# A change to a kernel

A Trainium2 kernel in raw Bass. Each change is traced through the code before it is run; then its result is given, and at the end why.

## The inputs

The reference program's inputs, by name, type and shape:

~~~text
L0_attn_x: float32 [32, 256, 128]
L0_attn_norm_gamma: float32 [128]
L0_attn_norm_beta: float32 [128]
L0_attn_in_w: float32 [128, 768]
L0_attn_in_b: float32 [768]
L0_attn_conv_w: float32 [256, 1, 3]
L0_attn_conv_b: float32 [256]
L0_attn_A_log: float32 [256, 64]
L0_attn_B_p: float32 [256, 64]
L0_attn_C_p: float32 [256, 64]
L0_attn_D_p: float32 [256]
L0_attn_out_w: float32 [256, 128]
L0_attn_out_b: float32 [128]
L0_ffn_gate_w: float32 [16, 128]
L0_ffn_Wg: float32 [16, 256, 128]
L0_ffn_Wu: float32 [16, 256, 128]
L0_ffn_Wd: float32 [16, 128, 256]
L0_ffn_Ws_g: float32 [256, 128]
L0_ffn_Ws_u: float32 [256, 128]
L0_ffn_Ws_d: float32 [128, 256]
L1_attn_qkv_w: float32 [128, 384]
L1_attn_qkv_b: float32 [384]
L1_attn_gate_w: float32 [128, 128]
L1_attn_gate_b: float32 [128]
L1_attn_ln_g: float32 [128]
L1_attn_ln_b: float32 [128]
L1_ffn_gate_w: float32 [128, 8]
L1_ffn_gate_b: float32 [8]
L1_ffn_w1: float32 [8, 128, 512]
L1_ffn_b1: float32 [8, 512]
L1_ffn_w2: float32 [8, 512, 128]
L1_ffn_b2: float32 [8, 128]
L1_ffn_ws1: float32 [128, 512]
L1_ffn_bs1: float32 [512]
L1_ffn_ws2: float32 [512, 128]
L1_ffn_bs2: float32 [128]
L2_attn_W_dq: float32 [128, 32]
L2_attn_W_uq: float32 [32, 128]
L2_attn_W_dkv: float32 [128, 32]
L2_attn_W_uk: float32 [32, 128]
L2_attn_W_uv: float32 [32, 128]
L2_attn_W_o: float32 [128, 128]
L2_ffn_base_W: float32 [128, 128]
L2_ffn_base_b: float32 [128]
L2_ffn_shared_A: float32 [16, 128]
L2_ffn_shared_B: float32 [128, 16]
L2_ffn_routed_A: float32 [6, 16, 128]
L2_ffn_routed_B: float32 [6, 128, 16]
L2_ffn_router_W: float32 [6, 128]
L2_ffn_router_b: float32 [6]
L3_attn_W_in: float32 [128, 128]
L3_attn_b_in: float32 [128]
L3_attn_W_out: float32 [128, 128]
L3_attn_b_out: float32 [128]
L3_attn_decay: float32 []
L3_attn_mix: float32 []
L3_ffn_in_proj_w: float32 [384, 128]
L3_ffn_in_proj_b: float32 [384]
L3_ffn_out_proj_w: float32 [128, 128]
L3_ffn_out_proj_b: float32 [128]
L3_ffn_ln1_g: float32 [128]
L3_ffn_ln1_b: float32 [128]
L3_ffn_ln2_g: float32 [128]
L3_ffn_ln2_b: float32 [128]
L3_ffn_w_group: float32 [128, 4]
L3_ffn_b_group: float32 [4]
L3_ffn_w_expert: float32 [4, 128, 2]
L3_ffn_b_expert: float32 [4, 2]
L3_ffn_w1: float32 [8, 128, 256]
L3_ffn_b1: float32 [8, 256]
L3_ffn_w2: float32 [8, 256, 128]
L3_ffn_b2: float32 [8, 128]
~~~

## The kernel

This version passes the check below. Parts that the changes do not touch are left out, as marked.

~~~python
from contextlib import ExitStack, contextmanager
import concourse.bass as bass
from concourse import mybir
from concourse.alu_op_type import AluOpType as ALU
ACT = mybir.ActivationFunctionType
AX = mybir.AxisListType.X
F32 = mybir.dt.float32
BF16 = mybir.dt.bfloat16
I32 = mybir.dt.int32
ds = bass.ds
P = 128
NB, SEQ, D = 32, 256, 128
TPB = SEQ // P
NT = NB * TPB
UT = 4
U = UT * P
# ... lines 17 to 19 left out
CB = INNER // P
# ... lines 21 to 23 left out
E3, F3, G3 = 8, 256, 4
NH, HD = 16, 8
# ... lines 26 to 55 left out
    def sem(self):
        if self.held is None:
            self.held = self.semaphores.take(self)
        return self.held[0]
    def raises(self, steps):
        return self.per * steps
    def now(self, i, k):
        return self.sem, i * self.per + (self.held[1] + k)
    def last(self, i, k):
        return self.sem, i * self.per + (self.held[1] + k - self.per)
# ... lines 66 to 84 left out
class SlotSignal(Signal):
    def __init__(self, semaphores, name, per, u, of):
        super().__init__(semaphores, name, per)
        self.u, self.of = u, of
    def raises(self, steps):
        return self.per * len(range(self.u, steps, self.of))
# ... lines 91 to 97 left out
            def _(sp):
                for s in self.free:
                    sp.sem_inc(s, CREDIT)
# ... lines 101 to 113 left out
def build(nc, x_in, pack_in, maskb_in, w0_in, w1_in, w3_in, out, ktab, ychan, q_stack, k_stack, ones_rows, v_ones,
          m_parts, xs1, xs3, ys):
    ctx = ExitStack()
    with ctx:
        pool = Semaphores(nc, ctx, 48)
        def sem(name):
            return ctx.enter_context(nc.semaphore(name))
        def sig(name, per):
            return Signal(pool, name, per)
        def sb(name, shape, dt=F32, stack=ctx):
            return stack.enter_context(nc.sbuf_tensor(name, shape, dt))
        def bank(name, stack, n=1):
            return stack.enter_context(nc.psum_tensor(name, [P, n, 512], F32))
        x_res = sb("x_res", [P, NT, D])
# ... lines 128 to 135 left out
        def c(name, lo=0, n=None, rows=P):
            o, w = OFF[name]
            return pack[0:rows, o + lo:o + (w if n is None else lo + n)]
# ... lines 139 to 145 stand in the diff
        peed = sem("peed")
        filled = sem("filled")
# ... lines 148 to 153 left out
        n_chain, n_act, n_pe, n_filled, n_scattered = [0], [0], [0], [0], [0]
# ... lines 155 to 157 left out
        def every_row(name):
            return spread[:, SPREAD[name], :]
        def link(dve, ins):
            n_chain[0] += 1
            ins.then_inc(chained, 1)
            dve.wait_ge(chained, n_chain[0])
# ... lines 164 to 226 left out
        projections = {t: (Front(t, 1), dict(
            {k: sig(f"{t}_{k}", n) for k, n in (("kept", 1), ("pr", 2), ("hi", 2), ("r1", 2),
                                               ("mid", 2), ("lo", 2), ("v", 1), ("vc", 1))},
            stored=[SlotSignal(pool, f"{t}_stored{j}", 96, j, 3) for j in range(3)],
            v_stored=[SlotSignal(pool, f"{t}_v_stored{j}", 16, j, 3) for j in range(3)])) for t in ("p2", "p3")}
        attns = {t: dict(
            {k: sig(f"{t}_{k}", n) for k, n in (
# ... lines 234 to 240 stand in the diff
            @block.sync
            def _(sp):
                sp.dma_start(pack[:, :], pack_in).then_inc(loaded, 16)
                sp.wait_ge(loaded, 16)
            @block.vector
            def _(dve):
                link(dve, dve.memset(epsc[:, :], EPS))
# ... lines 248 to 251 left out
        def stats(src, twice=False):
            with nc.Block() as block:
# ... lines 254 to 281 left out
                def _(act):
                    act.wait_ge(chained, k0 + 8)
                    act.activation(rstd[:, :], tmpa[:, :], ACT.Sqrt).then_inc(acted, 1)
                    if twice:
                        act.wait_ge(chained, k0 + 8 + 5 + 4)
                        act.activation(rstd2[:, :], tmpa[:, :], ACT.Sqrt).then_inc(acted, 1)
        def norm_tiles(dve, done, dst, src, first, n, r, ready_to_write, extra=None):
# ... lines 289 to 304 left out
        with ExitStack() as st:
# ... lines 306 to 314 left out
            k_zero = sb("k_zero", [P, CB, P], stack=st)
# ... lines 316 to 321 left out
            with nc.Block() as block:
# ... lines 323 to 355 left out
                def _(pe):
                    pe.transpose(ps_t[:, 0, 0:P], c("alog"), ident).then_inc(k_turned, 1)
                    pe.wait_ge(chained, c0 + 1)
# ... lines 359 to 362 left out
                    pe.wait_ge(chained, c0 + 5 + CB)
# ... lines 364 to 402 left out
                def _(sp):
# ... lines 404 to 407 left out
                    sp.dma_start(ktab.rearrange("(b p) l -> p b l", p=P)[:, :, 0:P], k_zero[:, :, :]).then_inc(kready, 16)
                    sp.dma_start(ones_rows.rearrange("r h t -> (r h) t"), k_ones[:, :]).then_inc(filled, 16)
# ... lines 410 to 417 left out
        stats(x_res, twice=True)
        with ExitStack() as st_u:
            u_all = sb("u_all", [P, TPB, NB, INNER], stack=st_u)
            with ExitStack() as st:
# ... lines 422 to 424 left out
                up = [sb(f"a_up{j}", [P, CB, 2, SEQ + 2], stack=st) for j in range(S)]
# ... lines 426 to 430 left out
                with pool.loop_block(NU) as block:
                    ch0 = n_chain[0] + S
                    @block.vector
                    def _(dve):
# ... lines 435 to 438 left out
                        def keep(n, j, r):
                            for b in range(CB):
                                dve.wait_ge(*a_tr.now(n, b + 1))
                                dst = u_all[:, :, ds(n * 2, 2), b * P:(b + 1) * P]
# ... lines 443 to 462 left out
                    def _(pe):
                        pe.wait_ge(chained, ch0)
                        def turn(n, j, r):
                            turn_tiles(pe, fr_a.tps, ps_t[:, 0, :], nrm, UT, fr_a.nrm.now(n, 1), fr_a.hT.last(n, 1))
                        def project(n, j, r):
                            pe.wait_ge(*fr_a.hT.now(n, 1))
                            for b in range(CB):
                                pe.wait_ge(*a_up.last(n, b + 1))
                                pe.matmul(ps_u[:, b, :], c("inw", b * P, P), hT[j][:, :], start=True, stop=True
                                          ).then_inc(a_proj.sem, 1)
# ... lines 473 to 483 left out
                    def _(act):
                        act.wait_ge(chained, ch0)
                        def keep(n, j, r):
# ... lines 487 to 504 left out
            with ExitStack() as st:
                GC = 8
                QUADS = GC // 4
                STRIP = 32
                SLOTS = 4
# ... lines 510 to 514 left out
                with pool.loop_block(STEPS) as block:
                    k_zero = n_chain[0] + SLOTS
                    @block.sync
                    def _(sp):
                        sp.wait_ge(chained, k_zero)
# ... lines 520 to 531 left out
                    def _(dve):
                        for j in range(SLOTS):
                            link(dve, dve.memset(tz[j][:, :, 0:P - STRIP], 0.0))
                        with dve.Fori(0, STEPS) as i:
                            def stage(j):
                                dve.wait_ge(*b_mm.last(i, QUADS * (j + 1)))
                                dve.tensor_copy(us[j][:, :, :, :].rearrange("p h c b -> p h b c"),
                                                u_all[:, :, :, ds((i * SLOTS + j) * GC, GC)]).then_inc(b_st.sem, 1)
# ... lines 540 to 547 left out
                    def _(pe):
                        with pe.Fori(0, STEPS) as i:
                            for j in range(SLOTS):
# ... lines 551 to 555 left out
                                else:
                                    pe.wait_ge(*b_ev.last(i, j + SLOTS - 1))
                                    pe.wait_ge(*b_ea.last(i, j + SLOTS - 1))
# ... lines 559 to 568 left out
                    def _(act):
                        with act.Fori(0, STEPS) as i:
                            for j in range(SLOTS):
# ... lines 572 to 576 left out
                                dst = ychan[ds((i * SLOTS + j) * GC, GC)].rearrange("(q g) b t -> (g b) q t", g=4)
                                act.dma_start(dst, ysb[j][:, :, :]).then_inc(b_out[j].sem, 16)
        with ExitStack() as st:
# ... lines 580 to 591 left out
            with pool.loop_block(NU) as block:
                k_set = n_chain[0] + 2
                @block.sync
                def _(sp):
                    def load(n, j, r):
                        sp.wait_ge(*c_y.ago(n, CB, S))
                        for b in range(CB):
                            src = ychan[b * P:(b + 1) * P, ds(n * 2, 2), :]
                            sp.dma_start(yT[j][:, b, :].rearrange("p (b t) -> p b t", b=2), src
                                         ).then_inc(c_load[j].sem, 16)
                    staggered(sp, NU, S, (0, load))
# ... lines 603 to 629 left out
                def _(gp):
                    def biased(n, j, r):
                        gp.wait_ge(*c_grown.now(n, 1))
                        xs = x_res[:, ds(n * UT, UT), :]
                        gp.tensor_tensor(xs, xs, every_row("outb").unsqueeze(1).to_broadcast([P, UT, D]), ALU.add
                                         ).then_inc(c_biased.sem, 1)
                    staggered(gp, NU, S, (0, biased))
                @block.tensor
                def _(pe):
                    def turn(n, j, r):
                        turn_tiles(pe, fr_c.tps, ps_t[:, 0, :], nrm, UT, fr_c.nrm.now(n, 1), fr_c.hT.last(n, 1))
                    def project(n, j, r):
                        pe.wait_ge(*fr_c.hT.now(n, 1))
                        for b in range(CB):
                            pe.wait_ge(*c_z.last(n, b + 1))
                            pe.matmul(ps_v[:, b, :], c("inw", (CB + b) * P, P), hT[j][:, :], start=True, stop=True)
                            pe.matmul(ps_g[:, b, :], c("inw", (2 * CB + b) * P, P), hT[j][:, :],
                                      start=True, stop=True).then_inc(c_proj.sem, 1)
                    def project_out(n, j, r):
                        pe.wait_ge(*c_z.now(n, CB))
                        pe.wait_ge(*c_x.ago(n, 1, S))
                        for t in range(UT):
                            dst = ps_o[:, j, t * P:(t + 1) * P]
# ... lines 653 to 658 left out
                def _(act):
                    def keep(n, j, r):
# ... lines 661 to 679 left out
                    act.wait_ge(chained, k_set)
                    staggered(act, NU, S, (1, gated), (0, keep), (1, grown))
        def route(tag, src, weights, bias, n_out, logits, h_all=None, affine=None, fetch=None):
            fr, lg, kept, aff, put = routes[tag]
            S = 3
            with ExitStack() as st:
# ... lines 686 to 689 left out
                with pool.loop_block(NU) as block:
                    if fetch is not None:
                        @block.sync
                        def _(sp):
                            w, w_in = fetch
                            for e in range(w.shape[1]):
                                n_filled[0] += 16
                                sp.dma_start(w[:, e, :], w_in[e]).then_inc(filled, 16)
                            sp.wait_ge(filled, n_filled[0])
                    @block.vector
                    def _(dve):
# ... lines 701 to 714 left out
                        def keep(n, j, r):
                            dve.wait_ge(*lg.now(n, 1))
# ... lines 717 to 724 left out
                    def _(pe):
                        def turn(n, j, r):
                            turn_tiles(pe, fr.tps, ps_t[:, j, :], nrm[j], UT, fr.nrm.now(n, 1), fr.hT.ago(n, 1, S))
                        def project(n, j, r):
                            pe.wait_ge(*fr.hT.now(n, 1))
                            pe.wait_ge(*kept.ago(n, 1, S))
                            for t in range(UT):
                                ins = pe.matmul(ps_l[:, j, t * n_out:(t + 1) * n_out], hT[j][:, t * P:(t + 1) * P], weights,
                                                start=True, stop=True)
                            ins.then_inc(lg.sem, 1)
                        staggered(pe, NU, S, (2, project), (0, turn))
                    @block.scalar
                    def _(act):
                        def keep(n, j, r):
                            act.wait_ge(*fr.tps.now(n, 1))
                            act.wait_ge(*lg.ago(n, 1, S))
# ... lines 741 to 743 left out
                            if affine is not None:
                                act.activation(src[:, ds(n * UT, UT), :], nrm[j][:, :, :], ACT.Copy).then_inc(put.sem, 1)
# ... lines 746 to 755 left out
        with ExitStack() as st_d:
# ... lines 757 to 759 left out
            with ExitStack() as st:
# ... lines 761 to 770 left out
                with nc.Block() as block:
# ... lines 772 to 803 left out
                    def _(act):
                        act.wait_ge(chained, k0 + 3)
                        act.activation(score[:, :, :], score[:, :, :], ACT.Exp).then_inc(acted, 1)
                    @block.tensor
                    def _(pe):
                        pe.wait_ge(chained, k_lin)
# ... lines 810 to 814 left out
                        pe.wait_ge(chained, k_rows)
# ... lines 816 to 854 left out
                        def _(act):
                            with act.Fori(0, NB // S) as i:
                                for j in range(S):
                                    act.wait_ge(*g_mm.now(i, j + 1))
                                    act.activation(xg[:, :, ds(i * S + j, 1), :].rearrange("p e o s -> p e (o s)"),
                                                   ps_x[:, j, :].rearrange("p (e s) -> p e s", e=E0),
                                                   ACT.Copy).then_inc(g_x.sem, 1)
# ... lines 862 to 871 left out
                        def _(sp):
                            with sp.Fori(0, E0 // 2) as i:
                                for j in range(2):
                                    sp.wait_ge(*x_o.last(i, 2 * j + 2))
                                    sp.dma_start(w0[j][:, :], w0_in[ds(i * 2 + j, 1)].rearrange("o p w -> p (o w)")
                                                 ).then_inc(x_w[j].sem, 16)
# ... lines 878 to 1049 left out
        stats(x_res, twice=True)
        with ExitStack() as st:
# ... lines 1052 to 1066 left out
            with pool.loop_block(NB) as block:
                k_set = n_chain[0] + 1 + S
                @block.vector
                def _(dve):
# ... lines 1071 to 1085 left out
                    def negative(b, j, r):
                        dve.wait_ge(*l_k.now(b, 1))
                        dve.wait_ge(*l_qk.ago(b, 1, S))
                        dve.tensor_scalar(low[j][:, :, :], qk[j][:, :, :], 0.0, None, ALU.min).then_inc(l_low.sem, 1)
# ... lines 1090 to 1116 left out
                def _(pe):
                    pe.wait_ge(chained, k_set)
                    def turn(b, j, r):
                        turn_tiles(pe, fr_l.tps, ps_t[:, 0, :], nrm[j], TPB, fr_l.nrm.now(b, 1), fr_l.hT.last(b, 1))
                    def project(b, j, r):
# ... lines 1122 to 1129 left out
                        for t in range(TPB):
                            dst = ps_v[:, 0, t * D:(t + 1) * D]
# ... lines 1132 to 1150 left out
                def _(gp):
                    for n, (choices, _) in enumerate(rows_of):
                        gp.memset(pad[n][:, :, 0:D + 1], 0.0)
                        ins = gp.memset(pad[n][:, :, D + 1:D + 2], float(spare_of(choices)))
                    ins.then_inc(padded, 1)
# ... lines 1156 to 1165 left out
                def _(act):
                    act.wait_ge(chained, k_set)
                    def keep(b, j, r):
# ... lines 1169 to 1189 left out
        def sorted_experts(tag, sel, weight, src, xs, w, w_in, f_dim, func, normed=None):
# ... lines 1191 to 1198 left out
            with ExitStack() as st:
# ... lines 1200 to 1204 left out
                with ExitStack() as sta:
# ... lines 1206 to 1217 left out
                    with nc.Block() as block:
# ... lines 1219 to 1221 left out
                            def _(sp):
                                sp.dma_start(ws[:, :], w_in[n_exp]).then_inc(gb[4], 16)
# ... lines 1224 to 1266 left out
                        def _(pe):
                            pe.wait_ge(chained, k0 + 1)
                            flat = both[:, :, :].rearrange("p t e -> p (t e)")
                            pe.matmul(ps_c[:, 0, :], c("tri_st", 0, P), flat, start=True, stop=True)
                            pe.matmul(ps_c[:, 1, :], c("ones"), flat, start=True, stop=True).then_inc(peed, 1)
                steps = NU // 2
                per = NT * choices // steps
                with ExitStack() as sts:
# ... lines 1275 to 1291 left out
                    with pool.loop_block(steps) as block:
# ... lines 1293 to 1362 left out
                        if normed is not None:
                            @block.tensor
                            def _(pe):
# ... lines 1366 to 1374 left out
                                def project(i, j):
                                    pe.wait_ge(*kept_o[j].last(i, 1))
                                    pe.wait_ge(*acted_h[j].now(i, nf))
                                    for f in range(nf):
                                        ins = pe.matmul(ps_o[:, j, :], ws[:, f_dim + f * D:f_dim + (f + 1) * D],
                                                        hs[j][:, f, :], start=(f == 0), stop=(f == nf - 1))
                                    ins.then_inc(outs[j].sem, 1)
# ... lines 1382 to 1401 left out
                with ExitStack() as ste:
# ... lines 1403 to 1428 left out
                    with pool.loop_block(n_tiles) as block:
                        @block.sync
                        def _(sp):
                            def load(n, g):
                                sp.dma_start(xt[:, 2 * g:2 * g + 2, :],
                                             xs[ds(n * P, 2 * P), :].rearrange("(t p) w -> p t w", p=P)
                                             ).then_inc(e_load[g].sem, 16)
# ... lines 1436 to 1544 left out
                    def _(sp):
                        with sp.Fori(0, steps) as i:
                            for j in range(S):
                                sp.wait_ge(*adds[j].last(i, choices))
                                for k in range(choices):
                                    sp.dma_start(got[j][:, k], of_choice[k][:, ds((i * S + j) * CT, CT), :]
                                                 ).then_inc(loads[j].sem, 16)
# ... lines 1552 to 1573 left out
        with ExitStack() as st1:
# ... lines 1575 to 1577 left out
            lg = sb("lg1", [P, NT, E1], stack=st1)
            w = sb("w1", [P, E1, wide(F1)], stack=st1)
            route("m1", x_res, c("gate1"), c("gate1b"), E1, lg, h_all, fetch=(w, w1_in))
            with ExitStack() as st:
                t1 = sb("m1_t", [P, NT], stack=st)
                with nc.Block() as block:
# ... lines 1584 to 1596 left out
                    def _(act):
                        act.wait_ge(chained, k0 + 12)
                        act.activation(m2[:, :], m2[:, :], ACT.Exp).then_inc(acted, 1)
            sorted_experts("e1", (s1[:, :, :], s2[:, :, :]), (m1[:, :], m2[:, :]), x_res, xs1, w, w1_in, F1, ACT.Gelu,
                           normed=(h_all, x_res))
# ... lines 1602 to 1608 stand in the diff
                PARTS = 6 * 16
                nrm = [sb(f"{tag}_nrm{j}", [P, UT, P], stack=st) for j in range(S)]
                hT = [sb(f"{tag}_hT{j}", [P, U], stack=st) for j in range(S)]
                parts = [sb(f"{tag}_parts{j}", [P, 2, 3, U], BF16, stack=st) for j in range(S)]
                rest = [sb(f"{tag}_rest{j}", [P, 2, U], stack=st) for j in range(S)]
                v1 = [sb(f"{tag}_v{j}", [P, UT, NH, HD + 1], stack=st) for j in range(S)]
# ... lines 1615 to 1617 left out
                with pool.loop_block(NU) as block:
                    k_set = n_chain[0] + S
                    @block.vector
                    def _(dve):
# ... lines 1622 to 1637 left out
                        def split_on(n, j, r):
# ... lines 1639 to 1643 left out
                            dve.wait_ge(*s["v_stored"][j].last(r, 16))
                            to, got = v1[j][:, :, :, 0:HD], ps_v[:, 0, :].rearrange("p (t h e) -> p t h e", t=UT, h=NH)
                            if w["bv"] is None:
                                ins = dve.tensor_copy(to, got)
                            else:
                                bv = w["bv"].rearrange("p (h e) -> p h e", h=NH).unsqueeze(1).to_broadcast([P, UT, NH, HD])
# ... lines 1650 to 1655 stand in the diff
                            def kept(n, j, r):
                                gp.wait_ge(*fr.nrm.now(n, 1))
                                gp.tensor_tensor(keep[0][:, ds(n * UT, UT), :], nrm[j][:, :, :],
                                                 keep[1].unsqueeze(1).to_broadcast([P, UT, D]), ALU.add
                                                 ).then_inc(s["kept"].sem, 1)
                            staggered(gp, NU, S, (0, kept))
                    @block.tensor
                    def _(pe):
                        def turn(n, j, r):
                            turn_tiles(pe, fr.tps, ps_t[:, 0, :], nrm[j], UT, fr.nrm.now(n, 1), fr.hT.last(n, 1))
                        def project(n, j, r):
# ... lines 1667 to 1672 left out
                            for t in range(UT):
                                dst = ps_v[:, 0, t * D:(t + 1) * D]
# ... lines 1675 to 1678 left out
                    def _(act):
# ... lines 1680 to 1683 left out
                        def first_part(n, j, r):
                            for m in range(2):
                                act.wait_ge(*s["pr"].now(n, m + 1))
                                act.wait_ge(*s["stored"][j].last(r, PARTS))
# ... lines 1688 to 1698 left out
                    def _(sp):
                        sp.wait_ge(chained, k_set)
                        def store(n, j, r):
                            sp.wait_ge(*s["lo"].now(n, 2))
                            row = 0
                            for i in range(3):
                                to = [d.rearrange("h e a t -> (h e) a t")[:, row:row + 3 - i, ds(n * U, U)]
                                      for d in (q_stack, k_stack)]
                                sp.dma_start(to[0], parts[j][:, 0, 0:3 - i, :]).then_inc(s["stored"][j].sem, 16)
                                sp.dma_start(to[1], parts[j][:, 1, i:i + 1, :].to_broadcast([P, 3 - i, U])
                                             ).then_inc(s["stored"][j].sem, 16)
                                row += 3 - i
                            sp.wait_ge(*s["vc"].now(n, 1))
# ... lines 1712 to 1737 stand in the diff
                mrest = sb(f"{tag}_mrest", [NH, SEQ], stack=st)
                pt = [sb(f"{tag}_pt{n}", [P, HG, TPB, SEQ], stack=st) for n in range(2)]
                sums = [sb(f"{tag}_sums{n}", [P, SEQ], stack=st) for n in range(2)]
# ... lines 1741 to 1749 stand in the diff
                ps_s = bank(f"{tag}_ps_s", st)
                ps_m = bank(f"{tag}_ps_m", st)
                def run(eng, step):
                    for b in range(-2, 1):
                        step(b, b % SLOTS, b // SLOTS, first=True, turn=b >= -1, body=b >= 0, tail=False)
                    with eng.Fori(0, (NB - 4) // SLOTS) as i:
                        for v in range(1, SLOTS + 1):
                            step(i * SLOTS + v, v % SLOTS, i + v // SLOTS, first=True, turn=True, body=True, tail=True)
                    for b in range(NB - 3, NB + 1):
                        step(b, b % SLOTS, b // SLOTS, first=b + 2 < NB, turn=b + 1 < NB, body=b < NB, tail=True)
# ... lines 1760 to 1807 stand in the diff
                                dve.wait_ge(*at("nm", b, 0))
                            sv = ps_1[:, h % 2, :].rearrange("p (q k) -> p q k", q=TPB)
                            if causal:
# ... lines 1811 to 1814 left out
                        def norm(b, g):
# ... lines 1816 to 1818 left out
                            dve.reciprocal(rec[:, :, :], tv[:, :, :, HD]).then_inc(s["rec"].sem, 1)
# ... lines 1820 to 1825 left out
                        def step(b, u, r, first, turn, body, tail):
# ... lines 1827 to 1846 left out
                            if first:
                                dve.wait_ge(*at("mx", b + 2, NH))
# ... lines 1849 to 1853 left out
                    def _(gp):
                        def step(b, u, r, first, turn, body, tail):
                            if turn:
                                gp.wait_ge(*at("mmid", b + 1, 1))
                                gp.tensor_tensor(mpart[:, 2, :], mrest[:, :], mpart[:, 1, :], ALU.subtract
                                                 ).then_inc(s["mlo"].sem, 1)
                        run(gp, step)
# ... lines 1861 to 1870 stand in the diff
                                o = ps_1[:, h % 2, q * SEQ:q * SEQ + nk]
                                ins = pe.matmul(o, sq[u][:, h, q * P:(q + 1) * P], sk[u][:, h, 0:nk],
                                                start=True, stop=not causal)
                                if causal:
                                    ins = pe.matmul(o[:, q * P:nk], mskb[:, 0:P], mskb[:, P:2 * P],
                                                    start=False, stop=True)
                            ins.then_inc(s["s1"].sem, 1)
                        def scores(b, u, h):
# ... lines 1879 to 1881 left out
                            for t in range(TPB):
                                q0 = t * P if causal else 0
                                o = ps_2[:, h % 3, t * SEQ:(t + 1) * SEQ]
                                ins = pe.matmul(o[:, q0:], sk[u][:, h, t * P:(t + 1) * P], sq[u][:, h, q0:],
                                                start=True, stop=not causal)
                                if causal:
                                    ins = pe.matmul(o[:, q0:q0 + P], mskb[:, 0:P], mskb[:, 2 * P:3 * P],
                                                    start=False, stop=True)
                            ins.then_inc(s["s2"].sem, 1)
                        def weigh(b, u, g):
                            pe.wait_ge(*at("ex", b, HG * (g + 1)))
                            pe.wait_ge(*at("ev", b, g))
                            for t in range(TPB):
                                q0 = t * P if causal else 0
                                for j in range(HG):
                                    o = ps_o[32 * j:32 * j + VW, 0, q0:SEQ]
                                    ins = pe.matmul(o, vb[u][:, t, HG * g + j, :], pt[g % 2][:, j, t, q0:], start=(t == 0),
# ... lines 1899 to 1953 left out
                    def _(act):
# ... lines 1955 to 1970 left out
                        def step(b, u, r, first, turn, body, tail):
                            for g in range(GROUPS):
# ... lines 1973 to 1989 left out
                                if g == 2 and tail:
                                    act.wait_ge(*at("ot", b - 1, 1))
                                    act.wait_ge(*at("out", b - 1, 0))
# ... lines 1993 to 1998 stand in the diff
                w_turned = sb("w_turned2", [64, D], stack=st)
                ps_w = bank("w_ps2", st, 4)
                with nc.Block() as block:
                    k0, p0 = n_chain[0], n_pe[0]
                    @block.tensor
                    def _(pe):
                        pe_done(pe.transpose(ps_w[0:64, 0, 0:D], c("wlow"), ident))
                        pe.wait_ge(chained, k0 + 1)
# ... lines 2007 to 2013 left out
                    def _(dve):
                        dve.wait_ge(peed, p0 + 1)
# ... lines 2016 to 2023 stand in the diff
            h_all = sb("h_all2", [P, NT * P], stack=st2)
            comb = sb("comb2", [P, NT, E2 + 1], stack=st2)
            lg = sb("lg2", [P, NT, E2], stack=st2)
            route("m2", x_res, c("rout"), c("routb"), E2, lg, h_all)
            with ExitStack() as st:
                s1, s2, ex = (sb(f"m2_sel{j}", [P, NT, E2], stack=st) for j in range(3))
                m1, m2, t1 = (sb(f"m2_t{j}", [P, NT], stack=st) for j in range(3))
                with nc.Block() as block:
# ... lines 2032 to 2047 left out
                    def _(act):
                        act.wait_ge(chained, k0 + 3)
                        act.activation(ex[:, :, :], ex[:, :, :], ACT.Exp).then_inc(acted, 1)
            with ExitStack() as st:
# ... lines 2052 to 2058 left out
                with pool.loop_block(NU) as block:
                    k_set = n_chain[0] + S
# ... lines 2061 to 2082 left out
                    def _(pe):
                        pe.wait_ge(chained, k_set)
# ... lines 2085 to 2108 left out
                    def _(act):
                        def keep(n, j, r):
                            act.wait_ge(*m_o.ago(n, 1, S))
                            act.activation(hT[j][:, :], h_all[:, ds(n * U, U)], ACT.Copy).then_inc(m_c.sem, 1)
# ... lines 2113 to 2118 left out
        with ExitStack() as st:
# ... lines 2120 to 2130 left out
            with pool.loop_block(NU) as block:
                k_set = n_chain[0] + 3 + S
# ... lines 2133 to 2164 left out
                def _(gp):
                    def biased(n, j, r):
                        gp.wait_ge(*fr_s.nrm.now(n, 1))
                        xs = x_res[:, ds(n * UT, UT), :]
                        gp.tensor_tensor(xs, xs, every_row("bout3").unsqueeze(1).to_broadcast([P, UT, D]), ALU.add
                                         ).then_inc(s_biased.sem, 1)
                    staggered(gp, NU, S, (0, biased))
                @block.tensor
                def _(pe):
                    def turn(n, j, r):
                        turn_tiles(pe, fr_s.tps, ps_t[:, 0, :], nrm, UT, fr_s.nrm.now(n, 1), fr_s.hT.last(n, 1))
                    def project(n, j, r):
                        pe.wait_ge(*s_in.now(n, 1))
                        pe.wait_ge(*s_re.last(n, 1))
                        pe.matmul(ps_h[:, 0, :], c("win3"), mixed[j][:, :, :].rearrange("p b t -> p (b t)"),
                                  start=True, stop=True).then_inc(s_pr.sem, 1)
# ... lines 2181 to 2190 left out
                def _(act):
                    act.wait_ge(chained, k_set)
# ... lines 2193 to 2200 left out
                        act.activation(rel[j][:, :, :], ps_h[:, 0, :].rearrange("p (b t) -> p b t", b=2), ACT.Relu,
                                       bias=c("bin3")).then_inc(s_re.sem, 1)
# ... lines 2203 to 2212 stand in the diff
                gp = sb("m3_gp", [P, NT], stack=st)
                lg = sb("lg3", [P, NT, G3 + E3], stack=st)
                w = sb("w3", [P, E3, wide(F3)], stack=st)
                route("m3", x2, c("rt3"), c("rt3b"), G3 + E3, lg, None, (c("g1"), c("b1")), fetch=(w, w3_in))
                with ExitStack() as stm:
                    sel, ex = (sb(f"m3_g{j}", [P, NT, G3], stack=stm) for j in range(2))
                    el = sb("m3_el", [P, NT, 2], stack=stm)
                    tmp = sb("m3_tmp", [P, NT, 2], stack=stm)
                    sel2 = sb("m3_sel2", [P, NT, 2], stack=stm)
                    m1, t1 = (sb(f"m3_t{j}", [P, NT], stack=stm) for j in range(2))
                    with nc.Block() as block:
                        k0 = n_chain[0]
                        @block.vector
                        def _(dve):
# ... lines 2227 to 2237 left out
                            for g in range(G3):
# ... lines 2239 to 2241 left out
                        def _(act):
                            act.wait_ge(chained, k0 + 2)
                            act.activation(ex[:, :, :], ex[:, :, :], ACT.Exp).then_inc(acted, 1)
                            act.wait_ge(chained, k0 + 2 + 2 + 5 + 7 + 2)
                            act.activation(tmp[:, :, :], tmp[:, :, :], ACT.Exp).then_inc(acted, 1)
                sorted_experts("e3", (chosen[:, :, :],), (gp[:, :],), x2, xs3, w, w3_in, F3, ACT.Relu)
            collect("e3", 1, x2)
            stats(x2)
            with ExitStack() as st:
                S = 6
# ... lines 2252 to 2254 left out
                with pool.loop_block(NU) as block:
                    k_sink = n_chain[0] + 1
                    @block.gpsimd
                    def _(gp):
                        def shift(n, j, r):
                            xs = x_res[:, ds(n * UT, UT), :]
                            gp.tensor_tensor(xs, xs, c("b2").unsqueeze(1).to_broadcast([P, UT, D]), ALU.add).then_inc(z_s.sem, 1)
                        staggered(gp, NU, S, (0, shift))
# ... lines 2263 to 2276 left out
                    def _(act):
                        act.wait_ge(chained, k_sink)
# ... lines 2279 to 2287 left out
                    def _(sp):
                        def store(n, j, r):
                            sp.wait_ge(*z_a.now(n, 1))
                            sp.dma_start(out_t[:, ds(n * UT, UT), :], fin[j][:, :, :]).then_inc(z_d[j].sem, 16)
                        staggered(sp, NU, S, (0, store))
                        for j in range(S):
                            sp.wait_ge(*z_d[j].now(len(range(j, NU, S)) - 1, 16))
def kernel(**inputs):
# ... lines 2296 to 2388 left out
    ychan = nc.dram_tensor("ychan", (INNER, NB, SEQ), F32).ap()
    q_stack, k_stack = (nc.dram_tensor(n, (NH, HD, 6, NB * SEQ), BF16).ap() for n in ("q_stack", "k_stack"))
    ones_rows = nc.dram_tensor("ones_rows", (3, NH, SEQ), BF16).ap()
    v_ones = nc.dram_tensor("v_ones", (NT, P, NH * (HD + 1)), F32).ap()
# ... lines 2393 to 2398 left out
~~~

## The check

Each version is built for the chip and then run in the instruction-level simulator with its race detector on. The run must end, and the outputs must be finite and agree with the reference within bounds. A version can fail by a data race, a semaphore race, a deadlock, NaN or inf, wrong values, a read of memory that it has not written, or a refusal by the build. The simulator fills memory that was never written with NaN and refuses most reads of bytes that still belong to an earlier tile. The race detector takes semaphore waits and drains, with what follows from them, as order. Queue order serves between TensorE's matmuls and transposes, except in the row-tile case below; on another engine it does not order a compute instruction's write after an earlier compute instruction's read, whatever the distance. It also counts as data races, when nothing orders them, two engines on one PSUM bank and 32-partition quadrant, reads included; two matmuls from different row tiles of one tiling mode into one bank and quadrant; and two Pool instructions in which different Q7 cores both read or both write the same 16 partitions, the cores being counted from each operand's start partition. A wait on an engine's compute instruction covers its earlier compute instructions. Most reads of SBUF or PSUM bytes last written under another tensor's name are refused, padding included.

## Change 1, to the kernel above

~~~diff
--- before.py
+++ after.py
@@ -139,7 +139,9 @@
         ident = c("ident")
         loaded = sem("loaded")
         x_loaded = [sem(f"x_loaded{n}") for n in range(NT // 8)]
-        ones_in = [sem(f"ones_in{n}") for n in range(2)]
+        ones_in = sem("ones_in")
+        cleared = sem("cleared")
+        first_in = {t: [sem(f"{t}_first_in{u}") for u in range(4)] for t in ("h2", "h3")}
         kready = sem("kready")
         chained = sem("chained")
         acted = sem("acted")
@@ -234,7 +236,7 @@
                 ("s1", NH), ("mx", NH), ("nm", 1), ("mt", 1), ("mhi", 1), ("mr", 1), ("mmid", 1), ("mlo", 1), ("mout", 16),
                 ("min", 16), ("s2", NH), ("ex", NH), ("pv", 4), ("ev", 4), ("tu", 4), ("rec", 4), ("on", 4), ("ot", 1),
                 ("otc", 1), ("out", 1), ("x", 1))},
-            loaded=[SlotSignal(pool, f"{t}_loaded{u}", 64, u, 4) for u in range(4)]) for t in ("h2", "h3")}
+            loaded=[SlotSignal(pool, f"{t}_loaded{u}", 64, u + 4, 4) for u in range(4)]) for t in ("h2", "h3")}
         z_s, z_n, z_g, z_a = sig("z_shifted", 1), sig("z_normed", 1), sig("z_gain", 1), sig("z_done", 1)
         z_d = [SlotSignal(pool, f"z_stored{j}", 16, j, 6) for j in range(6)]
         with nc.Block() as block:
@@ -1602,7 +1604,9 @@
         collect("e1", 2, x_res)
         KR = 6 * HD
         KM = KR + 3
-        def project(tag, src, w, keep=None):
+        SLOTS = 4
+        VW = HD + 1
+        def project(tag, src, w, buffers, load, keep=None, clear=False):
             fr, s = projections[tag]
             with ExitStack() as st:
                 S = 3
@@ -1650,6 +1654,16 @@
                                 ins = dve.tensor_tensor(to, got, bv, ALU.add)
                             ins.then_inc(s["vc"].sem, 1)
                         staggered(dve, NU, S, (0, normed), (2, split_on), (1, split))
+                        if clear:
+                            dve.wait_ge(loaded, 32)
+                            link(dve, dve.tensor_copy(buffers["mskb"][:, :], buffers["msk"][:, :]))
+                    if clear:
+                        @block.gpsimd
+                        def _(gp):
+                            gp.memset(buffers["zrow"][:, :, :], 0.0).then_inc(cleared, 1)
+                            for u in range(SLOTS):
+                                gp.memset(buffers["sk"][u][:, :, :], 0.0).then_inc(cleared, 1)
+                                gp.memset(buffers["sq"][u][:, :, :], 0.0).then_inc(cleared, 1)
                     if keep is not None:
                         @block.gpsimd
                         def _(gp):
@@ -1712,26 +1726,31 @@
                             sp.dma_start(v_ones[ds(n * UT, UT)].rearrange("t p w -> p t w"),
                                          v1[j][:, :, :, :].rearrange("p t h e -> p t (h e)")
                                          ).then_inc(s["v_stored"][j].sem, 16)
+                        if clear:
+                            sp.dma_start(buffers["msk"][:, :], maskb_in).then_inc(loaded, 16)
                         staggered(sp, NU, S, (0, store))
+                        if clear:
+                            sp.wait_ge(cleared, 2 * SLOTS + 1)
+                            for u in range(SLOTS):
+                                sp.dma_start(buffers["sk"][u][KR:KM, :, :], ones_rows).then_inc(ones_in, 16)
+                        for j in range(SLOTS * SEQ // U):
+                            sp.wait_ge(*s["stored"][j].now(0, PARTS))
+                            sp.wait_ge(*s["v_stored"][j].now(0, 16))
+                        for u in range(SLOTS):
+                            load(sp, u, u, first_in[tag.replace("p", "h")][u])
                         for j in range(S):
                             last = len(range(j, NU, S)) - 1
                             sp.wait_ge(*s["stored"][j].now(last, PARTS))
                             sp.wait_ge(*s["v_stored"][j].now(last, 16))
         HG = 4
         GROUPS = NH // HG
-        SLOTS = 4
-        def attend(tag, causal, dst, w):
+        def attend(tag, causal, dst, w, buffers, load):
             s = attns[tag]
-            n_att = list(attns).index(tag)
             scale = HD ** -0.5
-            VW = HD + 1
             def at(name, b, k):
                 return s[name].now(b, k)
             with ExitStack() as st:
-                sq = [sb(f"{tag}_sq{u}", [P, NH, SEQ], BF16, stack=st) for u in range(SLOTS)]
-                sk = [sb(f"{tag}_sk{u}", [P, NH, SEQ], BF16, stack=st) for u in range(SLOTS)]
-                zrow = sb(f"{tag}_zrow", [KM - KR, NH, SEQ], BF16, stack=st)
-                vb = [sb(f"{tag}_vb{u}", [P, TPB, NH, VW], stack=st) for u in range(SLOTS)]
+                sq, sk, vb, mskb = (buffers[n] for n in ("sq", "sk", "vb", "mskb"))
                 mx = sb(f"{tag}_mx", [P, NH, TPB], stack=st)
                 nm = sb(f"{tag}_nm", [P, TPB, NH], stack=st)
                 mpart = sb(f"{tag}_mpart", [NH, 3, SEQ], BF16, stack=st)
@@ -1741,9 +1760,6 @@
                 rec = sb(f"{tag}_rec", [P, TPB, HG], stack=st)
                 on = sb(f"{tag}_on", [P, TPB, NH, HD], stack=st)
                 oT = sb(f"{tag}_oT", [P, SEQ], stack=st)
-                if causal:
-                    msk = sb(f"{tag}_msk", [P, 3 * P], stack=st)
-                    mskb = sb(f"{tag}_mskb", [P, 3 * P], BF16, stack=st)
                 ps_1 = bank(f"{tag}_ps_1", st, 2)
                 ps_2 = bank(f"{tag}_ps_2", st, 3)
                 ps_o = bank(f"{tag}_ps_o", st)
@@ -1760,48 +1776,24 @@
                 def ahead(u, r, n):
                     return (u + n) % SLOTS, r + (u + n) // SLOTS
                 with pool.loop_block(NB) as block:
-                    k_zero = n_chain[0] + 2 * SLOTS + 1
-                    k_set = k_zero + (2 if causal else 1)
+                    k_set = n_chain[0] + 1
                     @block.sync
                     def _(sp):
-                        if causal:
-                            sp.dma_start(msk[:, :], maskb_in).then_inc(loaded, 16)
-                        sp.wait_ge(chained, k_zero)
-                        for u in range(SLOTS):
-                            sp.dma_start(sk[u][KR:KM, :, :], ones_rows).then_inc(ones_in[n_att], 16)
-                        def load(b, u):
-                            cols = ds(b * SEQ, SEQ)
-                            up = s["loaded"][u].sem
-                            sp.dma_start(sq[u][0:KR, :, :], q_stack.rearrange("h e a t -> (e a) h t")[:, :, cols]
-                                         ).then_inc(up, 16)
-                            sp.dma_start(sk[u][0:KR, :, :], k_stack.rearrange("h e a t -> (e a) h t")[:, :, cols]
-                                         ).then_inc(up, 16)
-                            sp.dma_start(sq[u][KR:KM, :, :], zrow[:, :, :]).then_inc(up, 16)
-                            sp.dma_start(vb[u][:, :, :, :].rearrange("p t h e -> p t (h e)"),
-                                         v_ones[ds(b * TPB, TPB)].rearrange("t p w -> p t w")).then_inc(up, 16)
                         def step(b, u, r, first, turn, body, tail):
                             if first and tail and not (isinstance(b, int) and b + 3 >= NB):
                                 sp.wait_ge(*at("pv", b, 0))
-                                load(b + 3, ahead(u, r, 3)[0])
+                                slot = ahead(u, r, 3)[0]
+                                load(sp, b + 3, slot, s["loaded"][slot].sem)
                             if turn:
                                 sp.wait_ge(*at("mlo", b + 1, 1))
                                 sp.wait_ge(*at("min", b + 1, 0))
                                 sp.dma_start(m_parts.rearrange("a h t -> h a t"), mpart[:, :, :]).then_inc(s["mout"].sem, 16)
                                 sp.wait_ge(*at("mout", b + 1, 16))
                                 sp.dma_start(sq[ahead(u, r, 1)[0]][KR:KM, :, :], m_parts).then_inc(s["min"].sem, 16)
-                        for b in range(SLOTS):
-                            load(b, b)
                         run(sp, step)
                     @block.vector
                     def _(dve):
-                        link(dve, dve.memset(zrow[:, :, :], 0.0))
-                        for u in range(SLOTS):
-                            link(dve, dve.memset(sq[u][:, :, :], 0.0))
-                            link(dve, dve.memset(sk[u][:, :, :], 0.0))
                         link(dve, dve.memset(ps_o[:, :, :], 0.0))
-                        if causal:
-                            dve.wait_ge(loaded, 32)
-                            link(dve, dve.tensor_copy(mskb[:, :], msk[:, :]))
                         def maximum(b, h):
                             dve.wait_ge(*at("s1", b, h + 1))
                             if h == 0:
@@ -1861,10 +1853,14 @@
                     @block.tensor
                     def _(pe):
                         pe.wait_ge(chained, k_set)
-                        pe.wait_ge(ones_in[n_att], 16 * SLOTS)
+                        pe.wait_ge(ones_in, 16 * SLOTS)
                         def max_scores(b, u, r, h):
-                            if h == 0:
-                                pe.wait_ge(*s["loaded"][u].now(r, 64))
+                            if h == 0 and isinstance(b, int) and b < SLOTS:
+                                pe.wait_ge(first_in[tag][u], 64)
+                                if b == 2:
+                                    pe.wait_ge(first_in[tag][3], 64)
+                            elif h == 0:
+                                pe.wait_ge(*s["loaded"][u].last(r, 64))
                             pe.wait_ge(*at("mx", b, h - 1))
                             for q in range(TPB):
                                 nk = (q + 1) * P if causal else SEQ
@@ -1993,6 +1989,20 @@
                                     act.activation(oT[:, :], ps_m[:, 0, 0:SEQ], ACT.Copy).then_inc(s["otc"].sem, 1)
                         run(act, step)
         stats(x_res)
+        sta = ExitStack()
+        heads_in = dict(
+            sq=[sb(f"h_sq{u}", [P, NH, SEQ], BF16, stack=sta) for u in range(SLOTS)],
+            sk=[sb(f"h_sk{u}", [P, NH, SEQ], BF16, stack=sta) for u in range(SLOTS)],
+            zrow=sb("h_zrow", [KM - KR, NH, SEQ], BF16, stack=sta),
+            vb=[sb(f"h_vb{u}", [P, TPB, NH, VW], stack=sta) for u in range(SLOTS)],
+            msk=sb("h_msk", [P, 3 * P], stack=sta), mskb=sb("h_mskb", [P, 3 * P], BF16, stack=sta))
+        def load_heads(sp, b, u, up):
+            cols = ds(b * SEQ, SEQ)
+            sp.dma_start(heads_in["sq"][u][0:KR, :, :], q_stack.rearrange("h e a t -> (e a) h t")[:, :, cols]).then_inc(up, 16)
+            sp.dma_start(heads_in["sk"][u][0:KR, :, :], k_stack.rearrange("h e a t -> (e a) h t")[:, :, cols]).then_inc(up, 16)
+            sp.dma_start(heads_in["sq"][u][KR:KM, :, :], heads_in["zrow"][:, :, :]).then_inc(up, 16)
+            sp.dma_start(heads_in["vb"][u][:, :, :, :].rearrange("p t h e -> p t (h e)"),
+                         v_ones[ds(b * TPB, TPB)].rearrange("t p w -> p t w")).then_inc(up, 16)
         with ExitStack() as st2:
             w_qkv = sb("w_qkv2", [P, 3, D], stack=st2)
             with ExitStack() as st:
@@ -2016,8 +2026,9 @@
                         link(dve, dve.tensor_copy(w_turned[:, :], ps_w[0:64, 0, 0:D]))
                         dve.wait_ge(peed, p0 + 2)
                         link(dve, dve.tensor_copy(w_qkv[:, :, :], ps_w[:, 1:4, 0:D]))
-            project("p2", x_res, dict(qk=(w_qkv[:, 0, :], w_qkv[:, 1, :]), b=(None, None), v=w_qkv[:, 2, :], bv=None))
-        attend("h2", True, x_res, dict(o=c("wo2")))
+            project("p2", x_res, dict(qk=(w_qkv[:, 0, :], w_qkv[:, 1, :]), b=(None, None), v=w_qkv[:, 2, :], bv=None),
+                    heads_in, load_heads, clear=True)
+        attend("h2", True, x_res, dict(o=c("wo2")), heads_in, load_heads)
         stats(x_res)
         RA = (E2 + 1) * R2
         with ExitStack() as st2:
@@ -2203,10 +2214,11 @@
                     staggered(act, NU, S, (2, positive), (0, turned))
         stats(x_res)
         with ExitStack() as st3:
-            x2 = sb("x2", [P, NT, D], stack=st3)
+            x2 = x_res
             project("p3", x_res, dict(qk=(c("wq3"), c("wk3")), b=(c("bq3"), c("bk3")), v=c("wv3"),
-                                      bv=every_row("bv3")), keep=(x2, every_row("bo3")))
-            attend("h3", False, x2, dict(o=c("wo3")))
+                                      bv=every_row("bv3")), heads_in, load_heads, keep=(x2, every_row("bo3")))
+            attend("h3", False, x2, dict(o=c("wo3")), heads_in, load_heads)
+            sta.close()
             stats(x2)
             with ExitStack() as st:
                 chosen = sb("chosen3", [P, NT, E3], stack=st)
~~~

### Trace

1. Hunks in order.
 - Semaphores: `ones_in` becomes one; `cleared` and eight `first_in` are new.
 - `loaded` SlotSignals start at `u + 4`.
 - `SLOTS` and `VW` move up; `project` gains `buffers`, `load`, `clear`.
 - DVE in `project` copies `msk` to `mskb`; Pool clears `zrow`, `sk`, `sq`.
 - SP in `project` loads `msk`, the ones rows and the first four blocks.
 - `attend` loses its own buffers, memsets, mask load and first loads; `k_set` becomes `n_chain[0] + 1`.
 - PE waits on `first_in`, then on `loaded[u].last(r, 64)`.
 - `heads_in` sits on a new stack `sta`.
 - `x2 = sb("x2", ...)` becomes `x2 = x_res`; `sta.close()` follows h3.

2. Clears. Pool increments `cleared` once for `zrow` and twice for each of 4 slots: 9. SP waits `2 * SLOTS + 1` = 9, then writes `sk[u][KR:KM]` (partitions 48 to 50) and, in `load`, `sq` and `sk` partitions 0 to 47. All memsets start at partition 0 in SBUF, so each Q7 core keeps its own 16 partitions, and Pool may write SBUF. `clear` is set for p2 and `keep` for p3, so only one Pool body exists per block. Every byte of `sq`, `sk`, `zrow` is written under its new name before PE reads it. Closed by the wait for 9.

3. Ones rows for h3. Are they still there? `load_heads` writes only `[0:KR]` of `sk`, and `sk[KR:KM]` has no printed writer after the ones rows are loaded. `ones_in` reaches 4 × 16 = 64 and stays; `pe.wait_ge(ones_in, 16 * SLOTS)` is met in both attends. Closed.

4. Mask. `loaded` is 16 from the pack; the `msk` DMA makes it 32. It is queued before the stores, and DVE waits 32 after its loop. `mskb` is wholly written by a linked copy. The extra link comes after the block's `k_set` was taken, and attend's `k_set = n_chain[0] + 1` counts it plus the `ps_o` memset. The removed `k_zero` and its SP wait guarded the old memsets, now guarded by `cleared`. Closed.

5. First loads. Blocks 0 to 3 are tokens 0 to 1023; U is 512, so `range(SLOTS * SEQ // U)` is j = 0, 1. SP waits `stored[0].now(0, 96)` and `stored[1].now(0, 96)`, and likewise 16 for `v_stored`. Could n = 3 supply part of slot 0's first 96? `act.wait_ge(*s["stored"][j].last(r, PARTS))` makes the rewriting of slot 0 wait for all of n = 0's stores, and the store of n = 3 waits on `lo`, which comes later in that chain. For `v_stored`, `dve.wait_ge(*s["v_stored"][j].last(r, 16))` does the same. The Trainium skill's DMA page says only the full increment shows that the data landed; these waits are for full counts. Later stores write other columns. Closed.

6. `first_in` is 4 DMAs × 16 = 64 per slot, one semaphore for each slot and attend. `"p2".replace("p", "h")` is "h2", the key PE uses. The DMAs may outlive the project block, but PE waits 64 before reading. In p3 the slots are refilled only after h2's block. Closed.

7. Steady loads. NB is 32; the Fori has 7 trips with v = 1 to 4, so b = 1 to 28 and `load(b + 3)` covers blocks 4 to 31. At b = 29 the integer test `b + 3 >= NB` skips. Each slot gets 7 loads, 448 in all, and `range(u + 4, 32, 4)` has 7 members: the count agrees.

8. PE's wait on those loads. Taking `max_scores` two blocks ahead, as DVE's `at("mx", b + 2, NH)` shows, b = -2 to 0 handles blocks 0 to 2 with `first_in`. Block 3 arrives as a symbolic value with r = 0, so `last(0, 64)` asks for nothing; `if b == 2` has already waited `first_in[tag][3]`. Block 4 has r = 1 and needs 64, the first load of slot 0. A middle block 15 has r = 3 and needs 192, the third load of slot 3. Block 31 has r = 7 and needs 448, the seventh. The waits are exact. The refill of block 4 waits `at("pv", 1, 0)`, so block 0 has been weighed. `m_parts` writes follow scores that already waited for the zero rows. Closed.

9. Space. `heads_in` takes 8 × 8192 + 8192 + 4 × 1152 + 1536 + 768 = 80640 bytes. The pack width and several buffers are left out, so no total can be formed. Stack nesting holds: nothing is allocated on `st3` before `sta.close()`, since x2 is now an alias.

10. The alias, in p3. `kept` waits `fr.nrm.now(n, 1)` and then writes `x_res[:, n * UT...]`. The normalising of unit n has already read that slice, and later units read other slices. No race there. The content changes, though: `x_res` now holds the normalised rows plus bo3, where before it kept the residual and a separate `x2` received them. h3, the m3 route's in-place affine and `collect("e3", 1, x2)` then all write the same bytes.

11. Who needs the old `x_res` after that? The last block has Pool run `gp.tensor_tensor(xs, xs, c("b2")..., ALU.add).then_inc(z_s.sem, 1)` with `xs = x_res[:, ds(n * UT, UT), :]`. Just before it, `stats(x2)` computes the statistics for normalising x2, and the signals `z_normed`, `z_gain`, `z_done` follow. So the block normalises x2, applies a gain, and combines it with the shifted residual. The normalising lines are left out.

12. Ordering in that block. `shift` contains no wait at all; it writes each `x_res` slice as soon as Pool starts. With separate tensors that was free. Now DVE's normalising reads of x2 are reads of those slices, on another engine. An ordering could only come from a wait on `z_s` ahead of the normalising; `z_s` counts shifted residual, and a normaliser of a separate x2 had no reason to wait for it. The Trainium skill's architecture page says engines run in parallel unless a semaphore stands between them. A Pool write and a DVE read of one slice are then unordered: a data race. Even with an order, the output would be built from x2 twice in place of the residual plus normalised x2, so values would be wrong as well.

13. Weighing. The moved loads, counts and clears close. The fault is `x2 = x_res` meeting the waitless `shift` in the final block. The race detector should report it before the outputs are compared; wrong values are the fallback if a hidden wait orders the two. A lack of space stays possible but cannot be shown. The forecast is a data race.

Verdict before the run: it fails with a data race (chance of passing: 6 in 100).

### Result

The version failed with a data race.

~~~text
RaceCondition: Single-core race (core 0)
READ(x_res) without proper synchronization with prior op WRITE(x_res) which is Pool instruction #540, but this READ is only synchronized with Pool instructions through #539.
Prior Instruction I-27284 :  PL TensorTensor out=[dt.float32@x_res_set:R[Pool_tmp_27293][[8192, 128], [1, 512]]] in=[dt.float32@x_res_set:R[Pool_tmp_27293][[8192, 128], [1, 512]], dt.float32@pack_set+6569:[[6721, 128], [0, 4], [1, 128]]] op=AluOpType.add  update:S[signal27]++1
Current Instruction I-27542 : ACT Activation out=[dt.float32@z_fin0_set:[[512, 128], [1, 128]]] in=[dt.float32@x_res_set:R[Activation_tmp_27534][[8192, 128], [1, 128]], dt.float32@z_sink_set:R[Activation_tmp_27538][[64, 128], [1, 1]], dt.float32@rstd_set:R[Activation_tmp_27540][[64, 128], [1, 1]], 0] func=ActivationFunctionType.Identity 
~~~

## Trying a fix

Steps 10 to 12 found it: Pool #540 (I-27284) is the `shift` write to `x_res`; ACT I-27542 is the unordered normalising read for `z_fin0`. This repair separates x2 and the residual without both beside `heads_in` in p3, so `ychan` holds the residual until `sta` closes.

~~~diff
--- before.py
+++ after.py
@@ -2215,9 +2215,24 @@
         stats(x_res)
         with ExitStack() as st3:
-            x2 = x_res
+            parked = sem("parked")
+            x_flat = x_res[:, :, :].rearrange("p n d -> p (n d)")
+            x_away = ychan[0:P, :, :].rearrange("p b t -> p (b t)")
+            with nc.Block() as block:
+                @block.sync
+                def _(sp):
+                    sp.dma_start(x_away, x_flat).then_inc(parked, 16)
+                    sp.wait_ge(parked, 16)
             project("p3", x_res, dict(qk=(c("wq3"), c("wk3")), b=(c("bq3"), c("bk3")), v=c("wv3"),
-                                      bv=every_row("bv3")), heads_in, load_heads, keep=(x2, every_row("bo3")))
-            attend("h3", False, x2, dict(o=c("wo3")), heads_in, load_heads)
+                                      bv=every_row("bv3")), heads_in, load_heads, keep=(x_res, every_row("bo3")))
+            attend("h3", False, x_res, dict(o=c("wo3")), heads_in, load_heads)
             sta.close()
+            x2 = sb("x2", [P, NT, D], stack=st3)
+            with nc.Block() as block:
+                @block.sync
+                def _(sp):
+                    sp.dma_start(x2[:, :, :].rearrange("p n d -> p (n d)"), x_flat).then_inc(parked, 16)
+                    sp.wait_ge(parked, 32)
+                    sp.dma_start(x_flat, x_away).then_inc(parked, 16)
+                    sp.wait_ge(parked, 48)
             stats(x2)
             with ExitStack() as st:
~~~

The final block again reads a separate x2 while `shift` writes the restored residual, so both the race and the lost values should go. Each partition moves 8192 floats, which fits the first 128 rows of `ychan`, and every copy is awaited at 16, 32 or 48. x2 is allocated after 80640 bytes are freed. Remaining risks are one more semaphore, a left-out use of `ychan`, and a value or timing fault that the race hid. Chance of passing: 83 in 100.

The patched version passed the check.

The run confirms that the final block is free of the race once the residual returns from `ychan` and x2 is its own tensor; it was not run on a chip. The patch cures the fault and keeps the early loads, adding two blocks with three awaited DMAs. "without both beside `heads_in` in p3" was a guess about space from left-out lines. Whether the saved residual alone mattered is also not proven.

## Why change 1 failed

A write on one engine and a read on another of the same bytes need a semaphore wait or a barrier between them; the check text states what counts as order, and the Trainium skill's architecture overview calls such unsynchronised access a real hazard. Before the change the separate `x2` kept the two engines on different bytes. On a chip the failing version could normalise shifted or unshifted rows.

The trace in hindsight. Step 12 decided it. Its false words are "DVE's normalising reads of x2" and "a Pool write and a DVE read"; the message shows ACT. The missing order is otherwise right. Steps 11 and 12 rested on left-out normalising lines; the result settles that no wait orders that read after the add. Recounting gives 80640 bytes, 7 loads per slot and 448, as stated. The second fault named, lost residual values, is absent from the patched version, where `ychan` keeps the residual and `x2` is separate in the last block; its effect alone was not run.

To carry over. When a change makes one name an alias of another buffer, list every later writer and reader of both names, and look for a wait or a barrier between engines that formerly touched separate tensors, above all where a writer such as `shift` has no wait. Check too whether the old contents are still needed; if they are, they have to be kept somewhere until their last reader.
